# A change to a kernel

A Trainium2 kernel in raw Bass. Each change is traced through the code before it is run; then its result is given, and at the end why.

## The inputs

From the reference program:

~~~python
kernel_name = 'mk_gnn_resnorm_d1_gnn_r64_535133'
_drawn_inputs = setup_inputs
def setup_inputs(seed: int=0):
    np.random.seed(seed)
    _w = jnp.asarray
    def _rec_inputs():
        import jax
        import jax.numpy as jnp
        _gk = jax.random.key(seed)
        x = -0.0002117 + 1 * jax.random.normal(jax.random.fold_in(_gk, 1), (100000, 256), jnp.float32)
        src = jax.random.randint(jax.random.fold_in(_gk, 2), (25000,), 0, 100000, jnp.int32)
        dst = jax.random.randint(jax.random.fold_in(_gk, 3), (25000,), 0, 100000, jnp.int32)
        _o = jnp.argsort(dst, stable=True)
        src = src[_o]
        dst = dst[_o]
        return (x, src, dst)
    x, src, dst = _rec_inputs()
    def _L0_gnn_setup():
        import jax, jax.numpy as jnp
        import numpy as np
        N_NODES = 100000
        N_EDGES = 25000
        D_FEAT = 256
        HIDDEN = 256
        OUT = 256
        def _glorot(key, shape):
            fan_in, fan_out = shape
            lim = np.sqrt(6.0 / (fan_in + fan_out))
            return jax.random.uniform(key, shape, jnp.float32, -lim, lim)
        def _sage_conv(x, src, dst, W_l, b_l, W_r):
            msgs = x[src]
            agg = jax.ops.segment_sum(msgs, dst, num_segments=N_NODES)
            deg = jax.ops.segment_sum(jnp.ones((src.shape[0],), x.dtype), dst, num_segments=N_NODES)
            mean = agg / jnp.maximum(deg, 1.0)[:, None]
            return mean @ W_l + b_l + x @ W_r
        key = jax.random.key(seed)
        ks = jax.random.split(key, 8)
        x = jax.random.normal(ks[0], (N_NODES, D_FEAT), jnp.float32)
        edge_index = jax.random.randint(ks[1], (2, N_EDGES), 0, N_NODES, jnp.int64)
        return {'x': x, 'edge_index': edge_index, 'W1_l': _glorot(ks[2], (D_FEAT, HIDDEN)), 'b1': jnp.zeros((HIDDEN,), jnp.float32), 'W1_r': _glorot(ks[3], (D_FEAT, HIDDEN)), 'W2_l': _glorot(ks[4], (HIDDEN, HIDDEN)), 'b2': jnp.zeros((HIDDEN,), jnp.float32), 'W2_r': _glorot(ks[5], (HIDDEN, HIDDEN)), 'W3': _glorot(ks[6], (HIDDEN, OUT)), 'b3': jnp.zeros((OUT,), jnp.float32)}
    _L0_gnn_all = _L0_gnn_setup()
    _L0_gnn_in = {k: v for k, v in _L0_gnn_all.items() if k in ('W1_l', 'b1', 'W1_r', 'W2_l', 'b2', 'W2_r', 'W3', 'b3')}
    del _L0_gnn_all
    return {'x': x, 'src': src, 'dst': dst, 'L0_gnn_W1_l': _L0_gnn_in['W1_l'], 'L0_gnn_b1': _L0_gnn_in['b1'], 'L0_gnn_W1_r': _L0_gnn_in['W1_r'], 'L0_gnn_W2_l': _L0_gnn_in['W2_l'], 'L0_gnn_b2': _L0_gnn_in['b2'], 'L0_gnn_W2_r': _L0_gnn_in['W2_r'], 'L0_gnn_W3': _L0_gnn_in['W3'], 'L0_gnn_b3': _L0_gnn_in['b3']}
def setup_inputs(seed=0):
    import zlib
    import numpy as np
    out = dict(_drawn_inputs(seed))
    spreads = {'L0_gnn_b1': (0.0, 0.1), 'L0_gnn_b2': (0.0, 0.1), 'L0_gnn_b3': (0.0, 0.1)}
    factors = {}
    for name, (base, spread) in spreads.items():
        noise = np.random.default_rng([zlib.crc32(name.encode()), seed]).standard_normal(out[name].shape)
        drawn = base * np.exp(spread * noise) if base else spread * noise
        out[name] = jnp.asarray(drawn.astype(out[name].dtype))
    for name, factor in factors.items():
        out[name] = (out[name] * factor).astype(out[name].dtype)
    return out
~~~

## The kernel

This version passes the check below. Parts that the changes do not touch are left out, as marked.

~~~python
from contextlib import ExitStack
import concourse.bass as bass
from concourse import mybir
P = 128
S = 4
G = S * P
U = 4
EPS = 1e-5
FAR = 1 << 20
def build(nc, x, src, dst, W1_l, b1, W1_r, W2_l, b2, W2_r, W3, b3, out):
    f32, f32r, i32 = mybir.dt.float32, mybir.dt.float32r, mybir.dt.int32
    ALU, ACT = mybir.AluOpType, mybir.ActivationFunctionType
    N, D = x.shape
    E = src.shape[0]
    K = D // P
    NG = -(-N // G)
    NI = NG // U
    NE = -(-E // G)
    EP = NE * G
    NT = EP // P
    Q = EP // 256
    QF, QR = E // 256, E % 256
    assert NG == NI * U and NE == NI and NT == 2 * Q and N < FAR and QF == Q - 1 and D == 256
    HALF = NE
    MIDDLE = HALF // 2
    X1R, X2R, X3, X1L, X2L = range(5)
    with ExitStack() as ctx:
        def sb(name, shape, dt=f32):
            return ctx.enter_context(nc.sbuf_tensor(name, shape, dt))
        def pb(name):
            return ctx.enter_context(nc.psum_tensor(name, [P, K, G], f32))
        def sem(name):
            return ctx.enter_context(nc.semaphore(name))
        h_tab = nc.dram_tensor("h_tab", [2 * EP, D], f32, kind="Internal").ap()
        xdb_tab = nc.dram_tensor("xdb_tab", [EP, D], f32, kind="Internal").ap()
        slot_tab = nc.dram_tensor("slot_tab", [N, 1], i32, kind="Internal").ap()
        seg_tab = nc.dram_tensor("seg_tab", [NE, 2, G], f32, kind="Internal").ap()
        ident = sb("ident", [P, P])
        w_raw = sb("w_raw", [P, 5, K, D])
# ... lines 40 to 45 stand in the diff
        xb = sb("xb", [P, 2, S, D])
        xt_hi = sb("xt_hi", [P, 2, K, G], f32r)
        xt_lo = sb("xt_lo", [P, 2, K, G], f32r)
        h_full = sb("h_full", [P, 2, K, G])
        h_hi = sb("h_hi", [P, 2, K, G], f32r)
        h_lo = sb("h_lo", [P, 2, K, G], f32r)
        y = sb("y", [P, 2, S, D])
        o = sb("o", [P, 2, S, D])
        stats = sb("stats", [P, S, 6])
        mv = sb("mv", [P, 2, S, 2])
        sd = sb("sd", [P, 2, S])
# ... lines 57 to 63 stand in the diff
        run = sb("run", [P, K, G])
        mean = sb("mean", [P, K, G])
        mean_hi = sb("mean_hi", [P, K, G], f32r)
        mean_lo = sb("mean_lo", [P, K, G], f32r)
        src_h = sb("src_h", [P, S, D])
        dst_h = sb("dst_h", [P, S, D])
        xdb = sb("xdb", [P, S, D])
        idx = sb("idx", [P, 3, NT], i32)
        own = sb("own", [P, NT], i32)
        base = sb("base", [P, NT], i32)
        slots = sb("slots", [P, NT], i32)
        h_row = sb("h_row", [P, NT], i32)
# ... lines 76 to 78 left out
        ps_x, ps_h1, ps_h2, ps_y = pb("ps_x"), pb("ps_h1"), pb("ps_h2"), pb("ps_y")
        ps_h = [ps_h1, ps_h2]
        pre = h_full[:, :, :, :].rearrange("p a k g -> p (a k g)")
# ... lines 82 to 92 left out
        w_in, b_in, made, cleared, e_in = (sem(n) for n in ("w_in", "b_in", "made", "cleared", "e_in"))
        w_hi_ok, w_ok, prep, turned_pre, idx_ok = (sem(n) for n in ("w_hi_ok", "w_ok", "prep", "turned_pre", "idx_ok"))
        seg_out, fill_out = sem("seg_out"), sem("fill_out")
        x_in = [sem(f"x_in{u}") for u in range(U)]
        y_out = [sem(f"y_out{b}") for b in range(2)]
        xt_ps, xhi_ok, xlo_ok = sem("xt_ps"), sem("xhi_ok"), sem("xlo_ok")
        l_ps = [sem("l1_ps"), sem("l2_ps")]
        l3_ps = sem("l3_ps")
        hf_ok = [sem("h1f_ok"), sem("h2f_ok")]
        hhi_ok = [sem("h1hi_ok"), sem("h2hi_ok")]
        hlo_ok = [sem("h1lo_ok"), sem("h2lo_ok")]
        xb_ok, y_ok, stats_ok, mv_ok, sd_ok, rs_ok, nb_ok, o_ok = (sem(n) for n in (
            "xb_ok", "y_ok", "stats_ok", "mv_ok", "sd_ok", "rs_ok", "nb_ok", "o_ok"))
        xs_in, xd_in, seg_in = sem("xs_in"), sem("xd_in"), sem("seg_in")
        xs_ps, xd_ps, src_ps, dst_ps = sem("xs_ps"), sem("xd_ps"), sem("src_ps"), sem("dst_ps")
        xsf_ok, xdf_ok = sem("xsf_ok"), sem("xdf_ok")
        xshi_ok, xdhi_ok, mhi_ok = sem("xshi_ok"), sem("xdhi_ok"), sem("mhi_ok")
        run_ok, mean_ok, xs_ok, xd_ok, mlo_ok = (sem(n) for n in ("run_ok", "mean_ok", "xs_ok", "xd_ok", "mlo_ok"))
        src_ok, dst_ok, xdb_ok = sem("src_ok"), sem("dst_ok"), sem("xdb_ok")
        src_out, dst_out, xdb_out = sem("src_out"), sem("dst_out"), sem("xdb_out")
        stage_ok, tab_out, slot_in, slots_ok = (sem(n) for n in ("stage_ok", "tab_out", "slot_in", "slots_ok"))
        row_ok = sem("row_ok")
        c_hs_in = [sem(f"c_hs_in{b}") for b in range(2)]
        c_hd_in = [sem(f"c_hd_in{b}") for b in range(2)]
        c_xb_in = [sem(f"c_xb_in{b}") for b in range(2)]
        c_seg_in = [sem(f"c_seg_in{b}") for b in range(2)]
# ... lines 119 to 126 stand in the diff
            if not (isinstance(value, int) and value <= 0):
                eng.wait_ge(s, value)
        def rows(t, g):
            first = min(g * G, N - G) if isinstance(g, int) else g * G
            return t[bass.ds(first, G), :].rearrange("(p s) d -> p s d", s=S)
        def slots_of(t, j, start=0):
            first = j * G + start
            return t[bass.ds(first, G), :].rearrange("(s p) d -> p s d", p=P)
# ... lines 135 to 139 left out
        def edge_passes(eng, step):
            for j in range(5):
                step(j, j % 2, 2)
            with eng.Fori(0, (NE - 7) // 2) as m:
                step(m * 2 + 5, 1, 2)
                step(m * 2 + 6, 0, 2)
            step(NE - 2, 1, 1)
            step(NE - 1, 0, 0)
        def slot_use(j, parity, n=16):
# ... lines 149 to 155 stand in the diff
            for n, w in enumerate((W1_r, W2_r, W3, W1_l, W2_l)):
                sp.dma_start(w_raw[:, n], w.rearrange("(k p) n -> p k n", p=P)).then_inc(w_in, 16)
# ... lines 158 to 164 stand in the diff
            sp.dma_start(slot_tab.rearrange("(p c) a -> p (c a)", p=125), fill[0:125, :]).then_inc(fill_out, 16)
            sp.wait_ge(prep, PREP_RDEG)
            for h in range(2):
                sp.dma_start(seg_tab[:, 0, h * 256:(h + 1) * 256], same[h:Q:2, :]).then_inc(seg_out, 16)
                sp.dma_start(seg_tab[:, 1, h * 256:(h + 1) * 256], rdeg[h:Q:2, :]).then_inc(seg_out, 16)
            sp.wait_ge(seg_out, 64)
            def store(g, b):
                sp.wait_ge(o_ok, g + 1)
                sp.dma_start(rows(out, g), o[:, b]).then_inc(y_out[b], 16)
            def edge_store(i, u):
                if u == 0:
                    sp.wait_ge(xdb_ok, i + 1)
                    sp.dma_start(slots_of(xdb_tab, i), xdb[:, :, :]).then_inc(xdb_out, 16)
                if u == 2:
                    sp.wait_ge(src_ok, (i + 1) * K)
                    sp.dma_start(slots_of(h_tab, i, EP), src_h[:, :, :]).then_inc(src_out, 16)
                if u == 3:
                    sp.wait_ge(dst_ok, (i + 1) * K)
                    sp.dma_start(slots_of(h_tab, i), dst_h[:, :, :]).then_inc(dst_out, 16)
            def body(i, first, last):
                for u in range(U):
                    g = i * U + u
                    if not first:
                        sp.wait_ge(xt_ps, (g - U + 1) * K)
                        sp.wait_ge(xb_ok, g - U + 1)
                        sp.dma_start(xn[:, u], rows(x, g)).then_inc(x_in[u], 16)
                    if not first:
                        store(g - U, u % 2)
                        edge_store(i - 1, u)
                    if u == 1:
                        after(sp, mean_ok, i)
                        sp.dma_start(seg[:, :, :].rearrange("p a g -> p (a g)"),
# ... lines 197 to 207 stand in the diff
            sp.wait_ge(mean_ok, NI)
            sp.wait_ge(xb_ok, NG)
            sp.wait_ge(xt_ps, NG * K)
            sp.wait_ge(y_ok, NG * K)
            def load(j, b):
                after(sp, c_hd_ps, (j - 1) * K)
                sp.dma_start(xn[:, 2 + b], slots_of(h_tab, j)).then_inc(c_hd_in[b], 16)
                after(sp, c_mean_ok, j - 1)
                sp.dma_start(seg_of(b), seg_tab[bass.ds(j, 1), :, :].rearrange("j a g -> j (a g)").to_broadcast([P, 2 * G]))\
                    .then_inc(c_seg_in[b], 16)
            def load_x(j, b):
                after(sp, c_y_ok, (j - 1) * K)
                sp.dma_start(xb[:, b], slots_of(xdb_tab, j)).then_inc(c_xb_in[b], 16)
# ... lines 221 to 226 stand in the diff
                if left:
                    load_x(j + 1, 1 - b)
            edge_passes(sp, step)
        @block.gpsimd
        def _(pool):
            staged = pool.alloc_register("staged")
            pool.reg_mov(staged, 1)
            def wait_staged():
                pool.wait_ge(stage_ok, pool.snap(staged, min_val=1, max_val=10 * NE))
# ... lines 236 to 244 left out
            nc.gpsimd.memset(run[:, :, :], 0.0).then_inc(cleared, 1)
# ... lines 246 to 248 left out
            nc.gpsimd.affine_select(out=ident[:, :], in_=ident[:, :], compare_op=ALU.not_equal, fill=1.0,
                                    base=0, pattern=[[-1, P]], channel_multiplier=1).then_inc(cleared, 1)
            nc.gpsimd.iota(own[:, :], [[P, NT]], base=0, channel_multiplier=1).then_inc(cleared, 1)
            nc.gpsimd.iota(base[:, :], [[P, NT]], base=EP, channel_multiplier=1).then_inc(cleared, 1)
# ... lines 253 to 259 stand in the diff
                if kind == 1:
                    after(pool, xdb_ok, i)
                nc.gpsimd.tensor_copy(e_stage[:, kind], idx[:, kind, bass.ds(i * S, S)]).then_inc(stage_ok, 1)
                wait_staged()
# ... lines 264 to 267 left out
            def note_slots(n):
                after(pool, tab_out, 16 * S * n)
# ... lines 270 to 276 left out
            def keep_slots(m):
                pool.wait_ge(slot_in, 16 * S * (m + 1))
                nc.gpsimd.tensor_copy(slots[:, bass.ds(m * S, S)], t_stage[:, 2]).then_inc(slots_ok, 1)
            def look_up(m):
                if isinstance(m, int) and m == 0:
                    pool.wait_ge(tab_out, 16 * S * NE)
# ... lines 283 to 296 left out
            def normalise(b):
                for s in range(S):
                    ins = nc.gpsimd.tensor_scalar(o[:, b, s], y[:, b, s], rs[:, b, s:s + 1], nb[:, b, s:s + 1], ALU.mult, ALU.add)
                ins.then_inc(o_ok, 1)
            def body(i, first, last, phase):
                for u in range(U):
# ... lines 303 to 305 left out
                    if not first:
                        pool.wait_ge(y_out[b], 8 * (g - 2 - b))
                    pool.wait_ge(x_in[u], 16 * (i + 1))
                    after(pool, y_ok, (g - 1) * K)
                    nc.gpsimd.tensor_tensor(xb[:, b], xn[:, u],
                                            b3_row[:, :].unsqueeze(1).to_broadcast([P, S, D]), ALU.add).then_inc(xb_ok, 1)
                    if not (first and u < 2):
                        normalise(b)
                    if u == 0:
                        pool.wait_ge(xd_in, 16 * S * (i + 1))
                        after(pool, xdb_out, 16 * i)
                        nc.gpsimd.tensor_tensor(xdb[:, :, :], xe[:, 1],
                                                b3_row[:, :].unsqueeze(1).to_broadcast([P, S, D]), ALU.add).then_inc(xdb_ok, 1)
# ... lines 319 to 328 left out
            with pool.Fori(1, MIDDLE) as i:
                body(i, False, False, 0)
            body(MIDDLE, False, False, 1)
            with pool.Fori(MIDDLE + 1, NI - 1) as i:
# ... lines 333 to 348 stand in the diff
                nc.gpsimd.tensor_copy(c_stage[:, b, 0], h_row[:, bass.ds(j * S, S)]).then_inc(stage_ok, 1)
                wait_staged()
                for s in range(S):
                    nc.gpsimd.indirect_dma_start(
                        out=xn[:, b, s], out_offset=None, in_=h_tab,
                        in_offset=bass.IndirectOffsetOnAxis(ap=c_stage[:, b, 0, s:s + 1], axis=0)).then_inc(c_hs_in[b], 16)
            def scatter(j, b):
                after(pool, c_out[b], 0 if isinstance(j, int) and j < 2 else slot_use(j - 2, b, 16 * S))
                nc.gpsimd.tensor_copy(c_stage[:, b, 1], idx[:, 2, bass.ds(j * S, S)]).then_inc(stage_ok, 1)
                wait_staged()
                pool.wait_ge(c_o_ok, pool.snap(scattered, min_val=1, max_val=NE))
                pool.reg_add(scattered, scattered, 1)
                for s in range(S):
                    nc.gpsimd.indirect_dma_start(
                        out=out, out_offset=bass.IndirectOffsetOnAxis(ap=c_stage[:, b, 1, s:s + 1], axis=0),
                        in_=o[:, b, s], in_offset=None, bounds_check=N - 1, oob_is_err=False).then_inc(c_out[b], 16)
            scattered = pool.alloc_register("scattered")
# ... lines 366 to 371 stand in the diff
                if not (isinstance(j, int) and j < 3):
                    scatter(j - 3, 1 - b)
                if not left:
# ... lines 375 to 379 left out
            pool.wait_ge(c_o_ok, pool.snap(scattered) - 1)
            pool.wait_ge(c_out[0], 16 * S * (NE // 2 + 1))
            pool.wait_ge(c_out[1], 16 * S * (NE // 2))
        @block.scalar
        def _(act):
# ... lines 385 to 391 left out
            act.dma_start(e_int[1:QF, 2], dst[255:FULL - 1].rearrange("(q j) -> q j", j=256)).then_inc(e_in, 16)
            act.dma_start(e_int[QF:Q, 2, 0:QR + 1], dst[FULL - 1:E].rearrange("(a j) -> a j", a=1)).then_inc(e_in, 16)
            act.dma_start(e_int[0:QF, 3], dst[1:FULL + 1].rearrange("(q j) -> q j", j=256)).then_inc(e_in, 16)
# ... lines 395 to 401 stand in the diff
                for k in range(K):
                    act.wait_ge(xt_ps, g * K + k + 1)
                    nc.scalar.copy(xt_hi[:, b, k], ps_x[:, k]).then_inc(xhi_ok, 1)
            def evac_h(g, n):
                for k in range(K):
                    act.wait_ge(l_ps[n], g * K + k + 1)
                    nc.scalar.activation(h_full[:, n, k], ps_h[n][:, k], ACT.Relu, bias=bias[:, n, k:k + 1]).then_inc(hf_ok[n], 1)
                    act.wait_ge(hf_ok[n], g * K + k + 1)
                    nc.scalar.copy(h_hi[:, n, k], h_full[:, n, k]).then_inc(hhi_ok[n], 1)
            def deviation(g, b):
                act.wait_ge(mv_ok, g + 1)
                nc.scalar.activation(sd[:, b], mv[:, b, :, 1], ACT.Sqrt, bias=eps[:, :]).then_inc(sd_ok, 1)
            def edges(i, u):
# ... lines 415 to 446 stand in the diff
                    if first and u == 0:
                        evac_x(g, 0)
                    evac_h(g, 0)
                    edges(i, u)
                    if not (first and u < 2):
                        deviation(g - 2, u % 2)
                    if not (last and u == U - 1):
                        evac_x(g + 1, (u + 1) % 2)
                    evac_h(g, 1)
                    edge_parts(i, u)
                if last:
                    deviation(NG - 2, 0)
                    deviation(NG - 1, 1)
            passes(act, body)
# ... lines 461 to 473 stand in the diff
            def second(j, b):
                for k in range(K):
                    after(act, c_hlo_ok, (j - 1) * K + k + 1)
                    act.wait_ge(c_l2_ps, j * K + k + 1)
# ... lines 478 to 486 stand in the diff
                act.wait_ge(y_out[b], 16 * (NG // 2))
            front(0, 0)
            mean_high(0, 0)
# ... lines 490 to 502 stand in the diff
            done = [0]
            def link(ins):
                done[0] += 1
                ins.then_inc(prep, 1)
# ... lines 507 to 512 left out
            link(nc.vector.tensor_tensor_scan(count, same, ones[0:Q, :], 0.0, ALU.mult, ALU.add))
            link(nc.vector.tensor_tensor_scan(whole, same, ones[0:Q, :], 1.0, ALU.mult, ALU.mult))
# ... lines 515 to 519 left out
            link(nc.vector.tensor_tensor_scan(rows3[0:1, 2, 0:Q], rows3[0:1, 1, 0:Q], rows3[0:1, 0, 0:Q], 0.0, ALU.mult, ALU.add))
# ... lines 521 to 524 left out
            link(nc.vector.scalar_tensor_tensor(count, whole, rows3[0:Q, 1, 0:1], count, ALU.mult, ALU.add))
            link(nc.vector.reciprocal(rdeg[0:Q, :], count))
            assert done[0] == PREP_RDEG
            link(nc.vector.tensor_copy(e_idx[0:Q, 0], p_src))
            link(nc.vector.tensor_scalar(e_idx[0:Q, 1], p_dst, float(N - 1), None, ALU.min))
            link(nc.vector.tensor_scalar(p_prev, p_dst, float(-FAR), None, ALU.add))
# ... lines 531 to 543 stand in the diff
            assert done[0] + 1 == PREP_END
            def low_x(g, b):
                for k in range(K):
                    dve.wait_ge(xhi_ok, g * K + k + 1)
                    nc.vector.tensor_tensor(xt_lo[:, b, k], ps_x[:, k], xt_hi[:, b, k].bitcast(f32), ALU.subtract).then_inc(xlo_ok, 1)
            def low_h(g, n):
                for k in range(K):
                    dve.wait_ge(hhi_ok[n], g * K + k + 1)
                    nc.vector.tensor_tensor(h_lo[:, n, k], h_full[:, n, k], h_hi[:, n, k].bitcast(f32), ALU.subtract).then_inc(hlo_ok[n], 1)
            def residual(g, b, l3, y_s):
                for k in range(K):
                    dve.wait_ge(l3, g * K + k + 1)
                    nc.vector.tensor_tensor(y[:, b, 2 * k:2 * k + 2].rearrange("p s d -> p (s d)"), ps_y[:, k],
                                            xb[:, b, 2 * k:2 * k + 2].rearrange("p s d -> p (s d)"), ALU.add).then_inc(y_s, 1)
            def moments(g, b, y_s, stats_s, mv_s):
                dve.wait_ge(y_s, (g + 1) * K)
                for s in range(S):
                    ins = nc.vector.bn_stats(stats[:, s], y[:, b, s])
                ins.then_inc(stats_s, 1)
                dve.wait_ge(w_hi_ok, 1)
                dve.wait_ge(stats_s, g + 1)
                for s in range(S):
                    ins = nc.vector.bn_aggr(mv[:, b, s], stats[:, s])
                ins.then_inc(mv_s, 1)
            def factors(g, b, sd_s, rs_s, nb_s):
                dve.wait_ge(sd_s, g + 1)
                nc.vector.reciprocal(rs[:, b], sd[:, b]).then_inc(rs_s, 1)
                dve.wait_ge(rs_s, g + 1)
                nc.vector.scalar_tensor_tensor(nb[:, b], mv[:, b, :, 0], -1.0, rs[:, b], ALU.mult, ALU.mult).then_inc(nb_s, 1)
            def residual_rows(g, b):
                dve.wait_ge(xb_ok, g + 1)
                after(dve, o_ok, g - 1)
                residual(g, b, l3_ps, y_ok)
            def moments_rows(g, b):
# ... lines 578 to 598 stand in the diff
                for u in range(U):
                    g = i * U + u
                    if first and u == 0:
                        low_x(g, 0)
# ... lines 603 to 626 stand in the diff
                for k in range(K):
                    dve.wait_ge(c_hs_ok, j * K + k + 1)
                    dve.wait_ge(c_run_ok, j * K + k + 1)
                    nc.vector.tensor_tensor_scan(run[:, k], marks, h_full[:, 0, k], run[:, k, G - 1:G], ALU.mult, ALU.add)\
                        .then_inc(c_run_ok, 1)
                dve.wait_ge(c_run_ok, (j + 2) * K)
# ... lines 633 to 641 stand in the diff
            def residual_edges(j, b):
                dve.wait_ge(c_xb_in[b], slot_use(j, b))
# ... lines 644 to 673 stand in the diff
            pe.wait_ge(cleared, 8)
            pe.wait_ge(prep, PREP_ENDS)
            for n in range(2):
                ins = nc.tensor.transpose(ps_y[:, 0, n * P:(n + 1) * P], tr[:, n], ident[:, :])
            ins.then_inc(turned_pre, 1)
# ... lines 679 to 681 left out
            for c in range(6):
                ins = nc.tensor.transpose(ps_h1[:, c // S, c % S * P:(c % S + 1) * P], e_idx[:, c // 2, c % 2 * P:(c % 2 + 1) * P], ident[:, :])
            ins.then_inc(turned_pre, 1)
            pe.wait_ge(w_ok, 1)
            pe.wait_ge(idx_ok, 6)
            def turn(ps, rows_of, k):
                for s in range(S):
                    ins = nc.tensor.transpose(ps[:, k, s * P:(s + 1) * P], rows_of[:, s, k * P:(k + 1) * P], ident[:, :])
                return ins
            def columns(parts, ps, m):
                first = True
                for w, hi, lo in parts:
                    for k in range(K):
                        for wx, a in ((w_hi, hi), (w_lo, hi), (w_hi, lo)):
                            end = k == K - 1 and a is lo and w == parts[-1][0]
                            ins = nc.tensor.matmul(ps[:, m], wx[:, w, k, m * P:(m + 1) * P], a[:, k], start=first, stop=end)
                            first = False
                return ins
            def by_rows(parts, ps, s):
                first = True
                for w, hi, lo in parts:
                    for k in range(K):
                        for a, wx in ((hi, w_hi), (hi, w_lo), (lo, w_hi)):
                            end = k == K - 1 and a is lo and w == parts[-1][0]
                            ins = nc.tensor.matmul(ps[:, s // 2, s % 2 * D:(s % 2 + 1) * D], a[:, k, s * P:(s + 1) * P],
# ... lines 707 to 709 left out
            def turn_rows(i, u, g):
                pe.wait_ge(x_in[u], 16 * (i + 1))
                for k in range(K):
                    turn(ps_x, xn[:, u], k).then_inc(xt_ps, 1)
            def last_layer(g, b, low_ok, y_s, l3):
                pe.wait_ge(low_ok, (g + 1) * K)
                for s in range(S):
                    if s % 2 == 0:
                        after(pe, y_s, (g - 1) * K + s // 2 + 1)
                    ins = by_rows([(X3, h_hi[:, b], h_lo[:, b])], ps_y, s)
                    if s % 2:
                        ins.then_inc(l3, 1)
            def edges(i, u):
                xs, xd = (xe_hi[:, 0], xe_lo[:, 0]), (xe_hi[:, 1], xe_lo[:, 1])
                if u == 0:
                    pe.wait_ge(xs_in, 16 * S * (i + 1))
                    for k in range(K):
                        turn(ps_x, xe[:, 0], k).then_inc(xs_ps, 1)
                if u == 1:
                    pe.wait_ge(xd_in, 16 * S * (i + 1))
                    for k in range(K):
                        turn(ps_x, xe[:, 1], k).then_inc(xd_ps, 1)
                if u == 2:
                    pe.wait_ge(xs_ok, i + 1)
                    for s in range(S):
                        ins = by_rows([(X1R, *xs)], ps_x, s)
                        if s % 2:
                            ins.then_inc(src_ps, 1)
                if u == 3:
                    pe.wait_ge(mlo_ok, i + 1)
                    pe.wait_ge(xd_ok, i + 1)
                    for s in range(S):
                        ins = by_rows([(X1R, *xd), (X1L, mean_hi, mean_lo)], ps_x, s)
                        if s % 2:
                            ins.then_inc(dst_ps, 1)
            def ps_x_free(i, u):
                if u == 0:
                    pe.wait_ge(xsf_ok, (i + 1) * K)
                if u == 1:
                    pe.wait_ge(xdf_ok, (i + 1) * K)
                if u == 2:
                    pe.wait_ge(src_ok, (i + 1) * K)
                if u == 3:
                    pe.wait_ge(dst_ok, (i + 1) * K)
            def body(i, first, last):
                for u in range(U):
# ... lines 756 to 760 left out
                    for m in range(K):
                        columns([(X1R, xt_hi[:, u % 2], xt_lo[:, u % 2])], ps_h1, m).then_inc(l_ps[0], 1)
# ... lines 763 to 765 left out
                    if not (last and u == U - 1):
                        ps_x_free(i, u)
                        turn_rows(i + (u + 1) // U, (u + 1) % U, g + 1)
                    pe.wait_ge(hlo_ok[0], (g + 1) * K)
                    after(pe, hf_ok[1], g * K)
                    for m in range(K):
                        columns([(X2R, h_hi[:, 0], h_lo[:, 0])], ps_h2, m).then_inc(l_ps[1], 1)
                if last:
                    last_layer(NG - 1, 1, hlo_ok[1], y_ok, l3_ps)
            passes(pe, body)
            pe.wait_ge(dst_ok, NE * K)
            pe.wait_ge(hf_ok[1], NG * K)
            pe.wait_ge(y_ok, NG * K)
            def turn_edges(j, b):
                pe.wait_ge(c_hs_in[b], slot_use(j, b, 16 * S))
                after(pe, c_hs_ok, j * K)
# ... lines 782 to 788 stand in the diff
            def step(j, b, left):
                if left:
                    turn_edges(j + 1, 1 - b)
                pe.wait_ge(c_mlo_ok, j + 1)
                pe.wait_ge(c_hdlo_ok, (j + 1) * K)
                after(pe, c_hf_ok, j * K)
                for m in range(K):
                    columns([(X2R, xe_hi[:, b], xe_lo[:, b]), (X2L, xt_hi[:, b], xt_lo[:, b])], ps_h2, m).then_inc(c_l2_ps, 1)
                if not (isinstance(j, int) and j == 0):
                    last_layer(j - 1, 1 - b, c_hlo_ok, c_y_ok, c_l3_ps)
                if not left:
# ... lines 800 to 827 left out
~~~

## The check

Each version is built for the chip and then run in the instruction-level simulator with its race detector on. The run must end, and the outputs must be finite and agree with the reference within bounds. A version can fail by a data race, a semaphore race, a deadlock, NaN or inf, wrong values, a read of memory that it has not written, or a refusal by the build. The simulator fills memory that was never written with NaN and refuses most reads of bytes that still belong to an earlier tile.

## Change 1, to the kernel above

~~~diff
--- before.py
+++ after.py
@@ -40,6 +40,7 @@
         w_hi = sb("w_hi", [P, 5, K, D], f32r)
         w_lo = sb("w_lo", [P, 5, K, D], f32r)
         bias = sb("bias", [P, 2, K])
+        b1_row = sb("b1_row", [P, D])
         b3_row = sb("b3_row", [P, D])
         eps = sb("eps", [P, 1])
         xn = sb("xn", [P, U, S, D])
@@ -57,7 +58,7 @@
         rs = sb("rs", [P, 2, S])
         nb = sb("nb", [P, 2, S])
         xe = sb("xe", [P, 2, S, D])
-        xe_full = sb("xe_full", [P, K, G])
+        xe_full = sb("xe_full", [P, 2, K, G])
         xe_hi = sb("xe_hi", [P, 2, K, G], f32r)
         xe_lo = sb("xe_lo", [P, 2, K, G], f32r)
         seg = sb("seg", [P, 2, G])
@@ -119,8 +120,8 @@
         c_out = [sem(f"c_out{b}") for b in range(2)]
         c_hs_ps, c_hd_ps, c_l2_ps, c_l3_ps = (sem(n) for n in (
             "c_hs_ps", "c_hd_ps", "c_l2_ps", "c_l3_ps"))
-        c_hs_ok, c_hdf_ok, c_hdhi_ok, c_hdlo_ok, c_run_ok, c_mean_ok, c_mhi_ok, c_mlo_ok = (sem(n) for n in (
-            "c_hs_ok", "c_hdf_ok", "c_hdhi_ok", "c_hdlo_ok", "c_run_ok", "c_mean_ok", "c_mhi_ok", "c_mlo_ok"))
+        c_hs_ok, c_hdhi_ok, c_hdlo_ok, c_run_ok, c_mean_ok, c_mhi_ok, c_mlo_ok = (sem(n) for n in (
+            "c_hs_ok", "c_hdhi_ok", "c_hdlo_ok", "c_run_ok", "c_mean_ok", "c_mhi_ok", "c_mlo_ok"))
         c_hf_ok, c_hhi_ok, c_hlo_ok, c_y_ok, c_stats_ok, c_mv_ok, c_sd_ok, c_rs_ok, c_nb_ok, c_o_ok = (sem(n) for n in (
             "c_hf_ok", "c_hhi_ok", "c_hlo_ok", "c_y_ok", "c_stats_ok", "c_mv_ok", "c_sd_ok", "c_rs_ok", "c_nb_ok", "c_o_ok"))
         def after(eng, s, value):
@@ -149,7 +150,6 @@
             return n * ((j - parity) // 2 + 1) if isinstance(j, int) else (j - parity + 2) * (n // 2)
         def seg_of(b):
             return (seg[:, :, :].rearrange("p a g -> p (a g)"), src_h[:, :, :].rearrange("p s d -> p (s d)"))[b]
-        hd_full = dst_h[:, :, :].rearrange("p (k a) d -> p k (a d)", k=K)
         block = ctx.enter_context(nc.Block())
         @block.sync
         def _(sp):
@@ -158,7 +158,8 @@
             for n, b in enumerate((b1, b2)):
                 for k in range(K):
                     sp.dma_start(bias[:, n, k:k + 1], b[k * P:(k + 1) * P].rearrange("(p a) -> p a", a=1)).then_inc(b_in, 16)
-            sp.dma_start(b3_row[:, :], b3.rearrange("(a n) -> a n", a=1).to_broadcast([P, D])).then_inc(b_in, 16)
+            for row, b in ((b1_row, b1), (b3_row, b3)):
+                sp.dma_start(row[:, :], b.rearrange("(a n) -> a n", a=1).to_broadcast([P, D])).then_inc(b_in, 16)
             for u in range(U):
                 sp.dma_start(xn[:, u], rows(x, u)).then_inc(x_in[u], 16)
             sp.wait_ge(cleared, 4)
@@ -197,11 +198,10 @@
                                      seg_tab[bass.ds(i, 1), :, :].rearrange("j a g -> j (a g)").to_broadcast([P, 2 * G]))\
                             .then_inc(seg_in, 16)
             passes(sp, body)
-            for g in range(NG - U, NG):
-                if g == NG - 1:
-                    sp.wait_ge(y_out[(g - 1) % 2], 16 * (NG // 2))
-                store(g, g % 2)
-                edge_store(NE - 1, g % U)
+            for u in range(U):
+                if u < U - 1:
+                    store(NG - U + u, u % 2)
+                edge_store(NE - 1, u)
             sp.wait_ge(dst_out, 16 * NE)
             sp.wait_ge(src_out, 16 * NE)
             sp.wait_ge(xdb_out, 16 * NE)
@@ -221,6 +221,8 @@
             load(0, 0)
             load(1, 1)
             load_x(0, 0)
+            sp.wait_ge(y_out[0], 16 * (NG // 2))
+            store(NG - 1, 1)
             def step(j, b, left):
                 if left > 1:
                     load(j + 2, b)
@@ -253,7 +255,7 @@
             pool.wait_ge(cleared, 10)
             pool.wait_ge(idx_ok, 6)
             pool.wait_ge(fill_out, 16)
-            pool.wait_ge(b_in, 80)
+            pool.wait_ge(b_in, 96)
             def gather(i, kind, ps, landed):
                 after(pool, landed, 16 * S * i)
                 after(pool, ps, i * K)
@@ -333,16 +335,15 @@
                 body(i, False, False, 2)
             body(NI - 1, False, True, 2)
             keep_slots(NE - 1)
-            for b in range(2):
-                pool.wait_ge(nb_ok, NG - 1 + b)
+            def normalise_last(g, b):
+                pool.wait_ge(nb_ok, g + 1)
                 pool.wait_ge(y_out[b], 16 * (NG // 2 - 1))
                 normalise(b)
+            normalise_last(NG - 2, 0)
             pool.wait_ge(row_ok, 1)
             pool.wait_ge(src_out, 16 * NE)
             pool.wait_ge(dst_out, 16 * NE)
             pool.wait_ge(xt_ps, NG * K)
-            for b in range(2):
-                pool.wait_ge(y_out[b], 16 * (NG // 2))
             def fetch(j, b):
                 after(pool, c_hs_in[b], 0 if isinstance(j, int) and j < 2 else slot_use(j - 2, b, 16 * S))
                 after(pool, c_hs_ps, (j - 1) * K)
@@ -366,6 +367,9 @@
             pool.reg_mov(scattered, 1)
             fetch(0, 0)
             fetch(1, 1)
+            normalise_last(NG - 1, 1)
+            for b in range(2):
+                pool.wait_ge(y_out[b], 16 * (NG // 2))
             def step(j, b, left):
                 if left > 1:
                     fetch(j + 2, b)
@@ -395,7 +399,7 @@
             act.dma_start(e_int[QF:Q, 3, 0:QR - 1], dst[FULL + 1:E].rearrange("(a j) -> a j", a=1)).then_inc(e_in, 16)
             act.wait_ge(w_in, 80)
             nc.scalar.copy(w_hi[:, :, :, :], w_raw[:, :, :, :]).then_inc(w_hi_ok, 1)
-            act.wait_ge(b_in, 80)
+            act.wait_ge(b_in, 96)
             act.wait_ge(cleared, 8)
             act.wait_ge(prep, PREP_END)
             def evac_x(g, b):
@@ -415,32 +419,24 @@
                 if u == 0:
                     for k in range(K):
                         act.wait_ge(xs_ps, i * K + k + 1)
-                        nc.scalar.copy(xe_full[:, k], ps_x[:, k]).then_inc(xsf_ok, 1)
+                        after(act, run_ok, i * K)
+                        after(act, xs_ok, i)
+                        nc.scalar.copy(xe_full[:, 0, k], ps_x[:, k]).then_inc(xsf_ok, 1)
                 if u == 1:
                     for k in range(K):
                         act.wait_ge(xd_ps, i * K + k + 1)
-                        act.wait_ge(xs_ok, i + 1)
-                        act.wait_ge(run_ok, (i + 1) * K)
-                        nc.scalar.copy(xe_full[:, k], ps_x[:, k]).then_inc(xdf_ok, 1)
+                        after(act, xd_ok, i)
+                        nc.scalar.copy(xe_full[:, 1, k], ps_x[:, k]).then_inc(xdf_ok, 1)
                 if u == 2:
-                    for k in range(K):
-                        act.wait_ge(src_ps, i * K + k + 1)
-                        after(act, src_out, 16 * i)
-                        nc.scalar.copy(src_h[:, 2 * k:2 * k + 2].rearrange("p s d -> p (s d)"), ps_x[:, k]).then_inc(src_ok, 1)
-                if u == 3:
-                    for k in range(K):
-                        act.wait_ge(dst_ps, i * K + k + 1)
-                        after(act, dst_out, 16 * i)
-                        nc.scalar.copy(dst_h[:, 2 * k:2 * k + 2].rearrange("p s d -> p (s d)"), ps_x[:, k]).then_inc(dst_ok, 1)
+                    act.wait_ge(mean_ok, i + 1)
+                    nc.scalar.copy(mean_hi[:, :, :], mean[:, :, :]).then_inc(mhi_ok, 1)
             def edge_parts(i, u):
                 if u == 0:
                     act.wait_ge(xsf_ok, (i + 1) * K)
-                    nc.scalar.copy(xe_hi[:, 0], xe_full[:, :, :]).then_inc(xshi_ok, 1)
+                    nc.scalar.copy(xe_hi[:, 0], xe_full[:, 0]).then_inc(xshi_ok, 1)
                 if u == 1:
                     act.wait_ge(xdf_ok, (i + 1) * K)
-                    nc.scalar.copy(xe_hi[:, 1], xe_full[:, :, :]).then_inc(xdhi_ok, 1)
-                    act.wait_ge(mean_ok, i + 1)
-                    nc.scalar.copy(mean_hi[:, :, :], mean[:, :, :]).then_inc(mhi_ok, 1)
+                    nc.scalar.copy(xe_hi[:, 1], xe_full[:, 1]).then_inc(xdhi_ok, 1)
             def body(i, first, last):
                 for u in range(U):
                     g = i * U + u
@@ -461,13 +457,10 @@
             def front(j, b):
                 for k in range(K):
                     act.wait_ge(c_hs_ps, j * K + k + 1)
-                    nc.scalar.activation(h_full[:, 0, k], ps_x[:, k], ACT.Relu, bias=bias[:, 0, k:k + 1]).then_inc(c_hs_ok, 1)
+                    nc.scalar.activation(h_full[:, 0, k], ps_x[:, k], ACT.Relu).then_inc(c_hs_ok, 1)
                 for k in range(K):
                     act.wait_ge(c_hd_ps, j * K + k + 1)
-                    after(act, c_hdlo_ok, j * K)
-                    nc.scalar.activation(hd_full[:, k], ps_h1[:, k], ACT.Relu, bias=bias[:, 0, k:k + 1]).then_inc(c_hdf_ok, 1)
-                    act.wait_ge(c_hdf_ok, j * K + k + 1)
-                    nc.scalar.copy(xe_hi[:, b, k], hd_full[:, k]).then_inc(c_hdhi_ok, 1)
+                    nc.scalar.activation(xe_hi[:, b, k], ps_h1[:, k], ACT.Relu).then_inc(c_hdhi_ok, 1)
             def mean_high(j, b):
                 act.wait_ge(c_mean_ok, j + 1)
                 nc.scalar.copy(xt_hi[:, b], mean[:, :, :]).then_inc(c_mhi_ok, 1)
@@ -478,9 +471,15 @@
                     nc.scalar.activation(h_full[:, 1, k], ps_h2[:, k], ACT.Relu, bias=bias[:, 1, k:k + 1]).then_inc(c_hf_ok, 1)
                     act.wait_ge(c_hf_ok, j * K + k + 1)
                     nc.scalar.copy(h_hi[:, b, k], h_full[:, 1, k]).then_inc(c_hhi_ok, 1)
-            def tail(j, b):
+            def deviation_edges(j, b):
                 act.wait_ge(c_mv_ok, j + 1)
                 nc.scalar.activation(sd[:, b], mv[:, b, :, 1], ACT.Sqrt, bias=eps[:, :]).then_inc(c_sd_ok, 1)
+            def finish_edges(j, b):
+                after(act, c_out[b], 0 if isinstance(j, int) and j < 2 else slot_use(j - 2, b, 16 * S))
+                act.wait_ge(c_nb_ok, j + 1)
+                for s in range(S):
+                    ins = nc.scalar.activation(o[:, b, s], y[:, b, s], ACT.Identity, bias=nb[:, b, s:s + 1], scale=rs[:, b, s:s + 1])
+                ins.then_inc(c_o_ok, 1)
             act.wait_ge(dst_out, 16 * NE)
             act.wait_ge(o_ok, NG)
             for b in range(2):
@@ -490,13 +489,17 @@
             def step(j, b, left):
                 if left:
                     front(j + 1, 1 - b)
+                if not (isinstance(j, int) and j < 2):
+                    deviation_edges(j - 2, b)
+                if left:
                     mean_high(j + 1, 1 - b)
+                second(j, b)
                 if not (isinstance(j, int) and j < 2):
-                    tail(j - 2, b)
-                second(j, b)
+                    finish_edges(j - 2, b)
                 if not left:
-                    tail(j - 1, 1 - b)
-                    tail(j, b)
+                    for n, c in ((j - 1, 1 - b), (j, b)):
+                        deviation_edges(n, c)
+                        finish_edges(n, c)
             edge_passes(act, step)
         @block.vector
         def _(dve):
@@ -531,13 +534,13 @@
             link(nc.vector.tensor_tensor(p_next, p_prev, seg_last, ALU.mult))
             link(nc.vector.tensor_scalar(e_idx[0:Q, 2], p_next, float(FAR), None, ALU.add))
             assert done[0] == PREP_IDX
+            dve.wait_ge(w_hi_ok, 1)
+            nc.vector.tensor_tensor(w_lo[:, :, :, :], w_raw[:, :, :, :], w_hi[:, :, :, :].bitcast(f32), ALU.subtract).then_inc(w_ok, 1)
             dve.wait_ge(turned_pre, 3)
             for n in range(3):
                 for h in range(2):
                     c = (2 * n + h) * P
                     nc.vector.tensor_copy(idx[:, n, h:NT:2], ps_h1[:, c // G, c % G:c % G + Q]).then_inc(idx_ok, 1)
-            dve.wait_ge(w_hi_ok, 1)
-            nc.vector.tensor_tensor(w_lo[:, :, :, :], w_raw[:, :, :, :], w_hi[:, :, :, :].bitcast(f32), ALU.subtract).then_inc(w_ok, 1)
             dve.wait_ge(seg_out, 64)
             dve.wait_ge(fill_out, 16)
             nc.vector.memset(stats[:, :, :], 0.0).then_inc(prep, 1)
@@ -578,21 +581,35 @@
                 moments(g, b, y_ok, stats_ok, mv_ok)
             def factors_rows(g, b):
                 factors(g, b, sd_ok, rs_ok, nb_ok)
+            def edges(i, u):
+                if u == 2:
+                    after(dve, src_out, 16 * i)
+                    for k in range(K):
+                        dve.wait_ge(src_ps, i * K + k + 1)
+                        nc.vector.tensor_tensor(src_h[:, 2 * k:2 * k + 2], ps_x[:, k].rearrange("p (s d) -> p s d", s=2),
+                                                b1_row[:, :].unsqueeze(1).to_broadcast([P, 2, D]), ALU.add).then_inc(src_ok, 1)
+                if u == 3:
+                    after(dve, dst_out, 16 * i)
+                    for k in range(K):
+                        dve.wait_ge(dst_ps, i * K + k + 1)
+                        nc.vector.tensor_tensor(dst_h[:, 2 * k:2 * k + 2], ps_x[:, k].rearrange("p (s d) -> p s d", s=2),
+                                                b1_row[:, :].unsqueeze(1).to_broadcast([P, 2, D]), ALU.add).then_inc(dst_ok, 1)
             def edge_parts(i, u):
                 if u == 0:
                     dve.wait_ge(seg_in, 16 * (i + 1))
                     for k in range(K):
                         dve.wait_ge(xsf_ok, i * K + k + 1)
                         after(dve, run_ok, (i - 1) * K + k + 1)
-                        nc.vector.tensor_tensor_scan(run[:, k], seg[:, 0], xe_full[:, k], run[:, k, G - 1:G], ALU.mult, ALU.add)\
+                        nc.vector.tensor_tensor_scan(run[:, k], seg[:, 0], xe_full[:, 0, k], run[:, k, G - 1:G], ALU.mult, ALU.add)\
                             .then_inc(run_ok, 1)
+                if u == 1:
                     dve.wait_ge(xshi_ok, i + 1)
-                    nc.vector.tensor_tensor(xe_lo[:, 0], xe_full[:, :, :], xe_hi[:, 0].bitcast(f32), ALU.subtract).then_inc(xs_ok, 1)
+                    nc.vector.tensor_tensor(xe_lo[:, 0], xe_full[:, 0], xe_hi[:, 0].bitcast(f32), ALU.subtract).then_inc(xs_ok, 1)
                     dve.wait_ge(run_ok, (i + 1) * K)
                     nc.vector.tensor_tensor(mean[:, :, :], run[:, :, :], seg[:, 1:2].to_broadcast([P, K, G]), ALU.mult).then_inc(mean_ok, 1)
-                if u == 1:
+                if u == 2:
                     dve.wait_ge(xdhi_ok, i + 1)
-                    nc.vector.tensor_tensor(xe_lo[:, 1], xe_full[:, :, :], xe_hi[:, 1].bitcast(f32), ALU.subtract).then_inc(xd_ok, 1)
+                    nc.vector.tensor_tensor(xe_lo[:, 1], xe_full[:, 1], xe_hi[:, 1].bitcast(f32), ALU.subtract).then_inc(xd_ok, 1)
                     dve.wait_ge(mhi_ok, i + 1)
                     nc.vector.tensor_tensor(mean_lo[:, :, :], mean[:, :, :], mean_hi[:, :, :].bitcast(f32), ALU.subtract).then_inc(mlo_ok, 1)
             def body(i, first, last):
@@ -603,24 +620,25 @@
                     low_h(g, 0)
                     if not (first and u < 2):
                         factors_rows(g - 2, u % 2)
+                    edges(i, u)
                     if not (last and u == U - 1):
                         low_x(g + 1, (u + 1) % 2)
                     if not (first and u == 0):
                         residual_rows(g - 1, (u + 1) % 2)
+                    edge_parts(i, u)
                     low_h(g, 1)
                     if not (first and u == 0):
                         moments_rows(g - 1, (u + 1) % 2)
-                    edge_parts(i, u)
                 if last:
                     factors_rows(NG - 2, 0)
+                    dve.wait_ge(slots_ok, NE)
+                    nc.vector.tensor_tensor(h_row[:, :], slots[:, :], base[:, :], ALU.min).then_inc(row_ok, 1)
                     residual_rows(NG - 1, 1)
                     moments_rows(NG - 1, 1)
                     factors_rows(NG - 1, 1)
             passes(dve, body)
-            dve.wait_ge(slots_ok, NE)
-            nc.vector.tensor_tensor(h_row[:, :], slots[:, :], base[:, :], ALU.min).then_inc(row_ok, 1)
             dve.wait_ge(o_ok, NG)
-            nc.vector.memset(run[:, :, :], 0.0).then_inc(c_run_ok, K)
+            nc.vector.memset(run[:, :, G - 1:G], 0.0).then_inc(c_run_ok, K)
             def front(j, b):
                 dve.wait_ge(c_seg_in[b], slot_use(j, b))
                 marks, counts = seg_of(b)[:, 0:G], seg_of(b)[:, G:2 * G]
@@ -633,9 +651,11 @@
                 after(dve, c_mhi_ok, j)
                 nc.vector.tensor_tensor(mean[:, :, :], run[:, :, :], counts.unsqueeze(1).to_broadcast([P, K, G]), ALU.mult)\
                     .then_inc(c_mean_ok, 1)
+            def low_dst(j, b):
                 for k in range(K):
                     dve.wait_ge(c_hdhi_ok, j * K + k + 1)
-                    nc.vector.tensor_tensor(xe_lo[:, b, k], hd_full[:, k], xe_hi[:, b, k].bitcast(f32), ALU.subtract).then_inc(c_hdlo_ok, 1)
+                    nc.vector.scalar_tensor_tensor(xe_lo[:, b, k], ps_h1[:, k], 0.0, xe_hi[:, b, k].bitcast(f32), ALU.max, ALU.subtract)\
+                        .then_inc(c_hdlo_ok, 1)
             def mean_low(j, b):
                 dve.wait_ge(c_mhi_ok, j + 1)
                 nc.vector.tensor_tensor(xt_lo[:, b], mean[:, :, :], xt_hi[:, b].bitcast(f32), ALU.subtract).then_inc(c_mlo_ok, 1)
@@ -644,30 +664,28 @@
                 after(dve, c_o_ok, j - 1)
                 residual(j, b, c_l3_ps, c_y_ok)
                 moments(j, b, c_y_ok, c_stats_ok, c_mv_ok)
-            def finish_edges(j, b):
+            def factors_edges(j, b):
                 factors(j, b, c_sd_ok, c_rs_ok, c_nb_ok)
-                after(dve, c_out[b], 0 if isinstance(j, int) and j < 2 else slot_use(j - 2, b, 16 * S))
-                dve.wait_ge(c_nb_ok, j + 1)
-                for s in range(S):
-                    ins = nc.vector.tensor_scalar(o[:, b, s], y[:, b, s], rs[:, b, s:s + 1], nb[:, b, s:s + 1], ALU.mult, ALU.add)
-                ins.then_inc(c_o_ok, 1)
             front(0, 0)
+            low_dst(0, 0)
             mean_low(0, 0)
             def step(j, b, left):
                 if left:
                     front(j + 1, 1 - b)
+                if not (isinstance(j, int) and j < 2):
+                    factors_edges(j - 2, b)
+                if left:
+                    low_dst(j + 1, 1 - b)
                     mean_low(j + 1, 1 - b)
-                if not (isinstance(j, int) and j < 2):
-                    finish_edges(j - 2, b)
                 for k in range(K):
                     dve.wait_ge(c_hhi_ok, j * K + k + 1)
                     nc.vector.tensor_tensor(h_lo[:, b, k], h_full[:, 1, k], h_hi[:, b, k].bitcast(f32), ALU.subtract).then_inc(c_hlo_ok, 1)
                 if not (isinstance(j, int) and j == 0):
                     residual_edges(j - 1, 1 - b)
                 if not left:
-                    finish_edges(j - 1, 1 - b)
+                    factors_edges(j - 1, 1 - b)
                     residual_edges(j, b)
-                    finish_edges(j, b)
+                    factors_edges(j, b)
             edge_passes(dve, step)
         @block.tensor
         def _(pe):
@@ -782,7 +800,7 @@
                 for k in range(K):
                     turn(ps_x, xn[:, b], k).then_inc(c_hs_ps, 1)
                 pe.wait_ge(c_hd_in[b], slot_use(j, b))
-                after(pe, c_hdf_ok, j * K)
+                after(pe, c_hdlo_ok, j * K)
                 for k in range(K):
                     turn(ps_h1, xn[:, 2 + b], k).then_inc(c_hd_ps, 1)
             turn_edges(0, 0)
~~~

### Trace

1. Diff, in order.
 - Buffers: `b1_row` (1 KiB) is new; `xe_full` doubles to [P,2,K,G].
 - `c_hdf_ok` and the `hd_full` alias of `dst_h` go.
 - SP: one more bias DMA (`b_in`); `store(NG - 1, 1)` moves behind the first edge loads.
 - Pool: waits `b_in` 96; the last normalise moves behind `fetch(0, 0)` and `fetch(1, 1)`, and the `y_out` waits with it.
 - Act: `src_h` and `dst_h` evacuation leaves; `mean_hi` moves to u == 2; edge Relu loses its bias; `finish_edges` (writes `o`) arrives.
 - Vector: `w_lo` moves up; it gains `src_h`/`dst_h` with b1; `edge_parts` shifts one u later in part; `h_row` moves before the last residual; the `run` memset shrinks; `low_dst` reads `ps_h1`.
 - PE: `turn_edges` waits `c_hdlo_ok` instead of `c_hdf_ok`.

2. Sizes: N=100000, G=512, so NG=196, NI=49, NE=49, K=2. Growth is 1 + 4 = 5 KiB per partition. The printed tensors sum to about 182 KiB, against roughly 208 usable in the Trainium skill's SBUF page. Lines 76 to 78 are not shown, but some 26 KiB remain.

3. `b_in`: four bias DMAs and two rows give 6·16 = 96, which Pool and Act wait for. Does Vector read `b1_row` unguarded? It has no `b_in` wait, but `low_h` precedes `edges` and waits `hhi_ok` from Act, which passed `act.wait_ge(b_in, 96)`. Ordered transitively.

4. `w_lo` moved before `turned_pre`. `w_hi_ok` needs `w_in` 80 and nothing of PE, so there is no cycle with PE, which waits `w_ok` afterwards. The printed preparation alias is `h_full`; lines 82 to 92 are left out, so other aliases cannot be read.

5. Row phase, cycle hunt. Act u=0 waits `xs_ps`, plus `run_ok` i·K and `xs_ok` i, both from trip i−1. Act u=2 waits `mean_ok` i+1, produced by Vector `edge_parts` u=1, which needs `xshi_ok` from the end of Act u=0. Vector u=2 `edges` waits `src_ps`; PE needs `xs_ok` i+1, made in Vector u=1. PE u=3 needs `mlo_ok` and `xd_ok`, made in Vector u=2, whose `mhi_ok` Act raises before its `deviation`. Vector's `factors_rows(g - 2)` precedes `edges` and waits `sd_ok`, which comes after Act's `edges`; Act's waits on Vector there concern earlier work only. At i=0, u=0, all three `after` values drop to zero. In a middle trip i=20, `xs_ok` 20 was raised in trip 19. No cycle.

6. Are the reused buffers still guarded after Act lost its `src_ps`/`dst_ps` waits? Act rewrites `xe_hi[:,0]` at i+1 after `xs_ps`, which PE raises after trip i's `by_rows`; the TensorE page says matmuls complete in program order. `xe_hi[:,1]` is covered by `xd_ps` likewise, and `mean_hi` by the earlier `xs_ps`. `xe_lo` and `mean_lo` follow through `xshi_ok`, `xdhi_ok` and `mhi_ok`. `xe_full[:,0]` waits both Vector readers, the scan (`run_ok`) and `xe_lo` (`xs_ok`); half 1 waits `xd_ok`. `mean` is overwritten only after Vector itself waited `mhi_ok`. `src_h` waits `src_out` 16·i. `ps_x[:,k]` is a separate bank per k, and `ps_x_free` still holds PE until `src_ok`/`dst_ok`.

7. Values: the tables now hold pre-activation plus b1; both `front` Relus drop the bias, so b1 enters once. `low_dst` computes max(ps_h1, 0) − hi, the same remainder. It has one PSUM input, as the Trainium skill's PSUM page requires. The new adds likewise pair `ps_x` with an SBUF broadcast, with shapes [P,2,256].

8. Handover. Vector: `factors_rows(194)`, then `slots_ok` 49. Pool reaches `keep_slots(48)` without needing residual 195: its last loop wait on `y_ok` is 194·K. It then normalises 194, bringing `o_ok` to 195, exactly what `residual_rows(195)` needs. SP stores 192, 193, 194 and the edge stores; Pool's `src_out`/`dst_out` waits are met. Does `fetch(0,0)` overwrite `xn[:,0]` under Pool's own add? `normalise_last` waited `nb_ok` 195, which follows residual 194 and `xb_ok` 195; `xt_ps` covers PE. Closed.

9. `normalise_last(195, 1)`: `y_out[1]` ≥ 16·97 counts odd stores through 193. SP's `store(195)` waits `y_out[0]` 16·98, so the overlapping last rows of `out` land after 194. SP's first loads need `y_ok` 392 and `xb_ok` 196, neither dependent on that store. Pool then waits both `y_out` at 16·98 before any scatter, and Act waits them before writing `o`. No hang, no DRAM race.

10. Edge phase. PE `turn_edges(j+1)` waits `c_hdlo_ok` (j+1)·K: all of `low_dst(j)`, done in Vector step j−1, which itself waited Act's `c_hdhi_ok`. So `ps_h1` is free of both readers, and Vector reads bank k only after Act left it. `xe_hi[:,1-b]` is rewritten after Act's `second(j - 1)` saw `c_l2_ps`. `h_full[:,0]` at j+1 follows `mean_high(j)`, hence scan j.

11. `deviation_edges(j-2)` needs `residual_edges(j-2)`, in Vector step j−1. `finish_edges(j-2)` needs `factors_edges(j-2)` in Vector step j, issued before `low_dst(j+1)`, and `c_out` of scatter j−4, issued in Pool step j−1. `y[:,b]` is overwritten by residual j only after `c_o_ok` j−1, which also frees `rs` and `nb`. For j=4, `slot_use(0, 0, 64)` = 64, right. The last trip j=48: residual 47 needs finish 45; residual 48 needs `c_o_ok` 47, finish 46, already in Act's step; then finish 47 and 48. All 49 are emitted.

12. Shrunken memset: the scan's initial operand is only `run[:, k, G - 1:G]`, and each scan writes the full row before `mean` reads it. Act `Identity` with [P,1] scale and bias is a legal form per the ScalarE page.

13. No fault found. The riskiest new access is Vector reading `ps_h1` late, closed by `after(pe, c_hdlo_ok, j * K)`; next is the delayed store 195, closed by the moved `y_out` waits. Residual doubt lies in the unshown aliases of step 4. The forecast is that the version passes.

Verdict before the run: it passes the check (chance of passing: 83 in 100).

### Result

The version passed the check.

## Why change 1 passed

A near version deadlocked:

~~~text
DeadlockException: Deadlock detected!
simulate(): machine quiescent with 37 timeline(s) still parked — deadlock:
  core 0 I-1111: parked on SemWait { wait: SyncWait { sync_type: semaphore, id: 159, ant_name: Some("dst_out"), wait_mode: sem_ge_imm, wait_value: Some(784), wait_reg: None }, receive_overhead_ns: 8 }
  core 0 I-1950: parked on SemWait { wait: SyncWait { sync_type: semaphore, id: 159, ant_name: Some("dst_out"), wait_mode: sem_ge_imm, wait_value: Some(784), wait_reg: None }, receive_overhead_ns: 4 }
[cut]
~~~

From that version to this one:

~~~diff
--- before.py
+++ after.py
@@ -199,9 +199,8 @@
                             .then_inc(seg_in, 16)
             passes(sp, body)
-            for g in range(NG - U, NG):
-                if g == NG - 1:
-                    sp.wait_ge(y_out[(g - 1) % 2], 16 * (NG // 2))
-                store(g, g % 2)
-                edge_store(NE - 1, g % U)
+            for u in range(U):
+                if u < U - 1:
+                    store(NG - U + u, u % 2)
+                edge_store(NE - 1, u)
             sp.wait_ge(dst_out, 16 * NE)
             sp.wait_ge(src_out, 16 * NE)
@@ -223,4 +222,6 @@
             load(1, 1)
             load_x(0, 0)
+            sp.wait_ge(y_out[0], 16 * (NG // 2))
+            store(NG - 1, 1)
             def step(j, b, left):
                 if left > 1:
@@ -427,4 +428,7 @@
                         after(act, xd_ok, i)
                         nc.scalar.copy(xe_full[:, 1, k], ps_x[:, k]).then_inc(xdf_ok, 1)
+                if u == 2:
+                    act.wait_ge(mean_ok, i + 1)
+                    nc.scalar.copy(mean_hi[:, :, :], mean[:, :, :]).then_inc(mhi_ok, 1)
             def edge_parts(i, u):
                 if u == 0:
@@ -434,7 +438,4 @@
                     act.wait_ge(xdf_ok, (i + 1) * K)
                     nc.scalar.copy(xe_hi[:, 1], xe_full[:, 1]).then_inc(xdhi_ok, 1)
-                if u == 2:
-                    act.wait_ge(mean_ok, i + 1)
-                    nc.scalar.copy(mean_hi[:, :, :], mean[:, :, :]).then_inc(mhi_ok, 1)
             def body(i, first, last):
                 for u in range(U):
@@ -625,8 +626,8 @@
                     if not (first and u == 0):
                         residual_rows(g - 1, (u + 1) % 2)
+                    edge_parts(i, u)
                     low_h(g, 1)
                     if not (first and u == 0):
                         moments_rows(g - 1, (u + 1) % 2)
-                    edge_parts(i, u)
                 if last:
                     factors_rows(NG - 2, 0)
~~~

The riskiest place is the handover to the edge phase. Pool now runs `normalise_last(NG - 1, 1)` only after `pool.wait_ge(dst_out, 16 * NE)`, which is 784. SP's `store(NG - 1, 1)` waits `o_ok` 196, which that normalise raises. The last increment of `dst_out` comes from `edge_store(NE - 1, 3)`, also on SP.

The near version has, for g = 195, `store(g, g % 2)` ahead of `edge_store(NE - 1, g % U)`. SP would then hold at `o_ok` 196, so the 49th `dst_out` DMA is never issued. Pool waits for that DMA, and it is Pool that must give the 196. The message shows I-1111 and I-1950 parked on `dst_out` 784. They are likely the Pool and Act waits; the message names no engine, and the SP wait is cut from it.

The passing version breaks the ring with `if u < U - 1:`. All three edge stores of the last trip (u = 0, 2 and 3) are issued, while store 195 follows `load_x(0, 0)`. Those loads wait `xb_ok` 196 and `y_ok` 392, neither of which needs store 195. Pool's `y_out` waits then precede scatter, and `sp.wait_ge(y_out[0], 16 * (NG // 2))` keeps store 195 after store 194.

The rule, read from the code: an engine's waits hold back everything issued behind them. How this behaves on a chip is not run.

The trace in hindsight. The forecast was right. Steps 8 and 9 decided it: SP issues "the edge stores; Pool's `src_out`/`dst_out` waits are met", and the loads do not depend on store 195. Step 13 ranks that handover only second and credits "the moved `y_out` waits". Those order the stores; the ring is broken by `if u < U - 1:`.

Step 8 is false in "`o_ok` to 195, exactly what `residual_rows(195)` needs": `after(dve, o_ok, g - 1)` asks for 194. Step 5 is false in "all three `after` values drop to zero": at i=0, u=0 Act has two, both 0, and Vector's is −1 then 0.

The pass settles the space and alias doubts of steps 2 and 4, which rested on left-out lines; step 8 also rests partly on left-out Pool loop lines.

To carry over. When a producer is moved behind a wait on one engine, list every instruction queued behind that producer's consumer on the other engine, and check that none of them gives the increment the moved producer now waits for.
